# A change to a kernel

A Trainium2 kernel in raw Bass. Each change is traced through the code before it is run; then its result is given, and at the end why.

## The kernel

This version passes the check below. Parts that the changes do not touch are left out, as marked.

~~~python
from contextlib import ExitStack
import math
import concourse.bass as bass
from concourse import mybir
F32 = mybir.dt.float32
I32 = mybir.dt.int32
BF16 = mybir.dt.bfloat16
ALU = mybir.AluOpType
ACT = mybir.ActivationFunctionType
AX = mybir.AxisListType.X
P = 128
N_NODES = 3125
N_EDGES = 53125
D = 128
DEPTH = 5
RADIAL = 32
CUTOFF = 5.0
EPS = 1e-5
# ... lines 19 to 28 stand in the diff
TILES = -(-N_NODES // P)
SIZES = (3, 6, 6, 6, 4)
FIRST = tuple(sum(SIZES[:b]) for b in range(len(SIZES)))
BATCHES = len(SIZES)
assert sum(SIZES) == TILES and max(SIZES) * P <= 2 * 512
NPAD = TILES * P
TAIL = N_NODES - (TILES - 1) * P
MAX_PASSES = -(-N_NODES // WIN)
POOL_MEANS = (2, 3, 4)
POOL_BATCHES = (3, 4)
ROW2 = D + 4
def build(nc, a, out):
    ctx = ExitStack()
    with ctx:
        def sb(name, shape, dt=F32):
            return ctx.enter_context(nc.sbuf_tensor(name, shape, dt))
        def pb(name):
            return ctx.enter_context(nc.psum_tensor(name, [P, 2 * 512], F32))
# ... lines 47 to 52 stand in the diff
        ones_bf = sb("ones_bf", [P, P], BF16)
# ... lines 54 to 56 left out
        win = sb("win", [P, WIN])
        pass_i = sb("pass_i", [P, MAX_PASSES], I32)
# ... lines 59 to 65 stand in the diff
        c_t = sb("c_t", [P, GROUPS * CH])
        turns_i = sb("turns_i", [P, GROUPS * CH], I32)
        dst0 = sb("dst0", [P, GROUPS * CH])
        dst_rel = sb("dst_rel", [P, GROUPS * CH])
# ... lines 70 to 75 left out
        base_i = sb("base_i", [P, GROUPS], I32)
        span_max = sb("span_max", [P, 1])
# ... lines 78 to 103 stand in the diff
        mv = sb("mv", [P, TILES, 2])
# ... lines 105 to 111 left out
        w3T = sb("w3T", [P, D])
# ... lines 113 to 119 stand in the diff
        nfb1_l = sb("nfb1_l", [P, 1])
        fw2 = sb("fw2", [P, DEPTH, D])
        fb2 = sb("fb2", [P, DEPTH, D])
# ... lines 123 to 129 left out
        row_b = sb("row_b", [P, DEPTH, D])
        row_b_l = sb("row_b_l", [P, D])
        gate_w = sb("gate_w", [P, 2])
        gate_wb = sb("gate_wb", [P, P])
        gate_b = sb("gate_b", [P, 1])
# ... lines 135 to 142 stand in the diff
        x_loaded = [sem(f"x_loaded{b}") for b in range(BATCHES)]
# ... lines 144 to 151 left out
        windows_ps = sem("windows_ps")
# ... lines 153 to 164 stand in the diff
        sum_full = sem("sum_full")
        sum_free = sem("sum_free")
        gate_in = sem("gate_in")
        gate_full = sem("gate_full")
        filter_ready = sem("filter_ready")
# ... lines 170 to 180 stand in the diff
        mean_full = sem("mean_full")
# ... lines 182 to 203 left out
        score_full = sem("score_full")
# ... lines 205 to 212 stand in the diff
            return row.unsqueeze(1).broadcast_to([P, n, D])
# ... lines 214 to 230 left out
            def own(ins):
                ins.then_inc(done, 1)
                eng.wait_ge(done, 1)
                eng.sem_inc(done, -1)
# ... lines 235 to 289 left out
        with nc.Block() as block:
            @block.sync
            def _(sp):
                def load(dst, src, done=edges_loaded):
                    sp.dma_start(dst, src).then_inc(done, 16)
                full = (GROUPS - 1) * GROUP
                sp.wait_ge(pads_set, 1)
# ... lines 297 to 305 left out
                load(dst_row[GROUPS - 1:GROUPS, LAST:GROUP],
                     a["dst"][N_EDGES - (GROUP - LAST):N_EDGES].rearrange("(a e) -> a e", a=1))
# ... lines 308 to 322 stand in the diff
                load_weight(lin1[:, :, :], a["L1_gnn_lin1_w"].rearrange("l k d -> k l d"))
                load_weight(lin2[:, :, :], a["L1_gnn_lin2_w"].rearrange("l k d -> k l d"))
                for dst, src in ((fb2, "fb2"), (lb2, "lin2_b"), (ln_g, "ln_g"), (ln_b, "ln_b")):
                    load_weight(dst[:, :, :], a["L1_gnn_" + src].partition_broadcast(P))
                load_weight(ln_gT[:, :], a["L1_gnn_ln_g"].rearrange("l d -> d l"), turned=True)
# ... lines 328 to 335 stand in the diff
                for b in range(BATCHES):
# ... lines 337 to 347 left out
            def _(pool):
# ... lines 349 to 354 left out
                pool.affine_select(out=ident[:, :], in_=ident[:, :], compare_op=ALU.not_equal, fill=1.0,
                                   base=0, pattern=[[-1, P]], channel_multiplier=1).then_inc(consts_made, 1)
# ... lines 357 to 364 left out
            def _(dve):
# ... lines 366 to 369 left out
                dve.memset(w_e[:, :], 0.0).then_inc(pads_set, 1)
                dve.memset(ones[:, :], 1.0)
# ... lines 372 to 379 stand in the diff
                dve.tensor_copy(win[:, :], win_i[:, :])
# ... lines 381 to 386 left out
                    centring_ready(dve, b)
# ... lines 388 to 395 stand in the diff
                dve.tensor_copy(least_b[:, :], least[:, 0:1].broadcast_to([GROUPS, P]))
                dve.tensor_copy(span_b[:, :], most[:, 0:1].broadcast_to([GROUPS, P])).then_inc(spans_spread, 1)
# ... lines 398 to 405 left out
                dve.tensor_tensor(dst0_g, dst0_g, base0[:, :].unsqueeze(2).broadcast_to([P, GROUPS, CH]), ALU.subtract)
        with nc.Block() as block:
# ... lines 408 to 417 stand in the diff
                    n = SIZES[b] if b < BATCHES - 1 else SIZES[b] - 1
                    sp.dma_start(out[FIRST[b] * P:(FIRST[b] + n) * P, :].rearrange("(t p) d -> p t d", p=P),
                                 x[:, FIRST[b]:FIRST[b] + n, :]).then_inc(stored, 16)
                sp.dma_start(out[(TILES - 1) * P:N_NODES, :], x[0:TAIL, TILES - 1, :]).then_inc(stored, 16)
                sp.wait_ge(stored, 16 * (BATCHES + 1))
            @block.gpsimd
            def _(pool):
                n_pass = pool.value_load(passes_i[0:1, 0:1], min_val=1, max_val=MAX_PASSES)
                own = own_of(pool, pool_own)
                def gather(tab, width):
# ... lines 428 to 442 stand in the diff
                    for b in POOL_MEANS:
                        pool.tensor_tensor(pos[:, nodes(b)], agg[:, nodes(b)], deg[:, nodes(b)], ALU.mult).then_inc(mean_full, 1)
                gather(table, D)
                with pool.Fori(0, DEPTH - 1):
                    gather(table, D)
                    means()
                    for b in POOL_BATCHES:
# ... lines 450 to 452 left out
                        pool.tensor_tensor(part, part, over_tiles(row_b_l[:, :], SIZES[b]), ALU.add).then_inc(tab_full_pool, 1)
                gather(table, D)
                means()
                for b in range(BATCHES):
                    pool.wait_ge(normed, 1)
                    pool.sem_inc(normed, -1)
                    pool.tensor_tensor(tiles(y, b), tiles(y, b), over_tiles(ln_g[:, DEPTH - 1, :], SIZES[b]), ALU.mult).then_inc(gained, 1)
# ... lines 460 to 462 left out
            def _(pe):
                n_pass = pe.value_load(passes_i[0:1, 0:1], min_val=1, max_val=MAX_PASSES)
                def prepare_weights():
                    pe.wait_ge(loaded, 16 * N_LOADS)
                    pe.transpose(pA[:, 0:P], w0[:, :], ident[:, :])
                    pe.transpose(pB[:, 0:P], w3[:, :], ident[:, :]).then_inc(w_turned, 1)
                    pe.wait_ge(w_taken, 1)
                    pe.sem_inc(w_taken, -1)
                    for l in range(DEPTH):
                        pe.matmul(pA[:, l * D:(l + 1) * D], fb1_ln2[:, l, :], fw2[:, l, :], start=True, stop=True)
                        last = pe.matmul(pB[:, l * D:(l + 1) * D], neg_ln2[:, :], lin2[:, l, :], start=True, stop=True)
                    last.then_inc(sums_ps, 1)
                    pe.wait_ge(fold_in, 1)
                    pe.sem_inc(fold_in, -1)
                    for l in range(1, DEPTH):
# ... lines 478 to 535 stand in the diff
                            pe.wait_ge(ready, 1)
# ... lines 537 to 541 left out
                        for k in range(SIZES[b]):
                            to, at = ps[:, k * D:(k + 1) * D], agg[:, tile_nodes(b, k)]
                            mm = pe.transpose(to, at, ident[:, :]) if weights is None else \
                                pe.matmul(to, at, weights, start=True, stop=True)
                        mm.then_inc(lin_full, 1)
# ... lines 547 to 613 left out
                def source_scores(b):
# ... lines 615 to 620 left out
                    mm.then_inc(col_full, 1)
# ... lines 622 to 624 left out
                for b in range(BATCHES):
# ... lines 626 to 630 left out
                    for at in range(0, n, 512):
                        mm = pe.matmul(ps[:, at:min(at + 512, n)], gate_wb[:, :], yT[:, at:min(at + 512, n)],
                                       start=True, stop=True)
# ... lines 634 to 640 stand in the diff
                plain_edges()
# ... lines 642 to 645 left out
            def _(act):
                n_pass = act.value_load(passes_i[0:1, 0:1], min_val=1, max_val=MAX_PASSES)
                def own(ins):
                    ins.then_inc(act_own, 1)
# ... lines 650 to 673 stand in the diff
                    act.activation(dst, dst, ACT.Ln, bias=1.0).then_inc(full, 1)
                def turned(b, ps):
                    act.wait_ge(yT_ps, 1)
                    act.sem_inc(yT_ps, -1)
                    act.activation(node_work[:, nodes(b)], ps[:, 0:SIZES[b] * P], ACT.Copy).then_inc(yT_full, 1)
                def next_table(maps):
# ... lines 680 to 701 left out
                    if maps:
                        act.wait_ge(rstd_full, 1)
                        act.sem_inc(rstd_full, -1)
                        for b in POOL_BATCHES:
                            for k, t in enumerate(tiles_in(b)):
                                ins = act.activation(table_rows[:, t, 0:D], table_rows[:, t, 0:D], ACT.Copy,
                                                     scale=rstd[:, t:t + 1])
                            ins.then_inc(scaled, 1)
                    for b in range(BATCHES):
# ... lines 711 to 713 left out
                        else:
                            act.wait_ge(tab_full, 1)
# ... lines 716 to 732 stand in the diff
                guess_power(act, pos[:, :], deg[:, 0:NPAD], -1.0)
                with act.Fori(0, DEPTH - 1):
# ... lines 735 to 737 left out
                for b in range(BATCHES):
# ... lines 739 to 741 left out
                    act.activation(node_work[:, nodes(b)], node_work[:, nodes(b)], ACT.Ln, bias=1.0).then_inc(log_full, 1)
# ... lines 743 to 745 left out
                for b in range(BATCHES):
# ... lines 747 to 749 left out
                    ins.then_inc(normed, 1)
# ... lines 751 to 762 left out
                for b in range(BATCHES):
                    act.wait_ge(rows_full, 1)
                    act.sem_inc(rows_full, -1)
                    own(act.activation(score[:, nodes(b)], rows_ps[b % 2][:, 0:SIZES[b] * P], ACT.Copy))
# ... lines 767 to 777 stand in the diff
# ... lines 778 to 780 left out
            def _(dve):
                n_pass = dve.value_load(passes_i[0:1, 0:1], min_val=1, max_val=MAX_PASSES)
                def own(ins):
# ... lines 784 to 792 stand in the diff
                    dve.sem_inc(angle_full, 1)
                    dve.wait_ge(loaded, 16 * N_LOADS)
# ... lines 795 to 801 left out
                    dve.tensor_copy(w3T[:, :], pB[:, 0:P]).then_inc(w_taken, 1)
# ... lines 803 to 831 left out
                def next_pass():
# ... lines 833 to 945 stand in the diff
                    return tile[:, :].unsqueeze(2).broadcast_to([P, TILES, D])
# ... lines 947 to 961 left out
                for b in range(BATCHES):
                    part = tiles(table_rows, b)[:, :, 0:D]
                    dve.tensor_tensor(part, part, per_tile(rstd[:, cols(b)]), ALU.mult).then_inc(tab_full, 1)
# ... lines 965 to 1056 left out
                for b in range(BATCHES):
                    part = tiles(table_rows, b)
# ... lines 1059 to 1061 left out
                    dve.tensor_scalar(part[:, :, D:D + 1], rows_ps[b % 2][:, 0:SIZES[b]].unsqueeze(2), gate_b[:, 0:1], None,
                                      ALU.add).then_inc(tab_full, 1)
# ... lines 1064 to 1070 stand in the diff
                    for k, t in enumerate(tiles_in(b)):
                        ins = dve.scalar_tensor_tensor(x[:, t, :], turned_ps[b % 2][:, k * D:(k + 1) * D], dcol[:, t:t + 1],
# ... lines 1073 to 1106 left out
~~~

## The check

Each version is built for the chip and then run in the instruction-level simulator with its race detector on. The run must end, and the outputs must be finite and agree with the reference within bounds. A version can fail by a data race, a semaphore race, a deadlock, NaN or inf, wrong values, a read of memory that it has not written, or a refusal by the build. The simulator fills memory that was never written with NaN and refuses most reads of bytes that still belong to an earlier tile.

## Change 1, to the kernel above

~~~diff
--- before.py
+++ after.py
@@ -19,10 +19,12 @@
 LN2 = math.log(2.0)
 CH = 8
 GROUP = CH * P
-Q = 4
 GROUPS = -(-N_EDGES // GROUP)
-TURNS = GROUPS // Q
-assert GROUPS == TURNS * Q
+PAIRS = GROUPS // 2
+assert GROUPS == 2 * PAIRS
+HALF = CH // 2
+RING = 10
+BASIS_RING = 4
 LAST = N_EDGES - (GROUPS - 1) * GROUP
 LAST_P, LAST_J = LAST // CH, LAST % CH
 WIN = 80
@@ -47,6 +49,7 @@
         def sem(name):
             return ctx.enter_context(nc.semaphore(name))
         table = nc.dram_tensor("table", [NPAD, D], F32, kind="Internal").ap()
+        basis_d = nc.dram_tensor("basis_d", [P, PAIRS, 512], F32, kind="Internal").ap()
         table2 = nc.dram_tensor("table2", [NPAD, ROW2], F32, kind="Internal").ap()
         ident = sb("ident", [P, P])
         ones = sb("ones", [P, P])
@@ -59,7 +62,7 @@
         pass_at = sb("pass_at", [P, MAX_PASSES])
         offset_i = sb("offset_i", [P, 1], I32)
         neg_offset = sb("neg_offset", [P, 1])
-        src_i = sb("src_i", [P, (GROUPS + Q) * CH], I32)
+        src_i = sb("src_i", [P, GROUPS * CH], I32)
         dst_i = sb("dst_i", [P, GROUPS * CH], I32)
         w_e = sb("w_e", [P, GROUPS * CH])
         c_e = sb("c_e", [P, GROUPS * CH])
@@ -78,26 +81,25 @@
         pass_hit = sb("pass_hit", [P, MAX_PASSES])
         passes_f = sb("passes_f", [P, 1])
         passes_i = sb("passes_i", [P, 1], I32)
-        basis = sb("basis", [P, TURNS * GROUP])
-        staged_src = sb("staged_src", [P, Q, CH], I32)
-        rows = sb("rows", [P, Q, CH, ROW2])
+        basis = sb("basis", [P, BASIS_RING, 512])
+        staged_src = sb("staged_src", [P, RING, CH], I32)
+        rows = sb("rows", [P, RING, CH, ROW2])
         table_rows = rows[:, :, :, :].rearrange("p q j w -> p (q j) w")
         onehot = sb("onehot", [P, 2, CH, WIN], BF16)
         scatter = sb("scatter", [P, 2, CH, WIN])
-        gate = sb("gate", [P, CH, WIN])
-        work = sb("work", [P, 4, 2, 512])
-        slog = work[:, 0, :, :]
-        hidden = work[:, 1, :, :]
-        filt = work[:, 2, :, :]
-        msg = work[:, 3, :, :]
-        node_work = work[:, :, :, :].rearrange("p a h e -> p (a h e)")
-        pos = sb("pos", [P, NPAD])
+        gate = sb("gate", [P, 2, CH, WIN])
+        hidden = sb("hidden", [P, 4, 512])
+        msg = sb("msg", [P, 4, 2, 512])
+        raw = msg
+        node_work = msg[:, :, :, :].rearrange("p a h e -> p (a h e)")
+        pos_wide = sb("pos", [P, NPAD + WIN])
+        pos = pos_wide[:, 0:NPAD]
         x = sb("x", [P, TILES, D])
         y = sb("y", [P, TILES, D])
         agg = sb("agg", [P, NPAD + WIN])
         deg = sb("deg", [P, NPAD + WIN])
         dst_row = agg[0:GROUPS, 0:GROUP].bitcast(I32)
-        score = basis[:, 0:NPAD + WIN]
+        score = pos_wide[:, :]
         deg_col = sb("deg_col", [P, TILES])
         dcol = sb("dcol", [P, TILES])
         stats = sb("stats", [P, TILES, 6])
@@ -113,7 +115,7 @@
         b0 = sb("b0", [P, D])
         b3 = sb("b3", [P, D])
         fw1 = sb("fw1", [P, DEPTH, D])
-        fw1_q = sb("fw1_q", [P, Q, D])
+        fw1_l = sb("fw1_l", [P, D])
         fb1 = sb("fb1", [P, DEPTH])
         fb1_l = sb("fb1_l", [P, 1])
         nfb1 = sb("nfb1", [P, DEPTH])
@@ -135,8 +137,10 @@
         fb1_ln2, lnb_wide, glin = (pos[:, n * DEPTH * D:(n + 1) * DEPTH * D].rearrange("p (l d) -> p l d", d=D)
                                    for n in range(3))
         pA, pB, pC, pD = pb("pA"), pb("pB"), pb("pC"), pb("pD")
-        sum_ps = (pC[:, 0:WIN], pC[:, 512:512 + WIN])
-        deg_sum_ps = (pD[:, 0:WIN], pD[:, 512:512 + WIN])
+        hid_ps = (pA[:, 0:512], pA[:, 512:1024], pB[:, 0:512], pB[:, 512:1024])
+        filt_ps = (pC[:, 0:512], pC[:, 512:1024])
+        sum_ps = (pD[:, 0:WIN], pD[:, 512:512 + WIN])
+        deg_sum_ps = (pC[:, 0:WIN], pC[:, 512:512 + WIN])
         turned_ps = (pA, pB)
         rows_ps = (pC, pD)
         edges_loaded = sem("edges_loaded")
@@ -153,12 +157,14 @@
         w_turned = sem("w_turned")
         w_taken = sem("w_taken")
         sums_ps = sem("sums_ps")
-        basis_w = sem("basis_w")
+        raw_in = [sem(f"raw_in{n}") for n in range(4)]
+        basis_out = [sem(f"basis_out{n}") for n in range(BASIS_RING)]
+        basis_in = [sem(f"basis_in{n}") for n in range(BASIS_RING)]
         angle_full = sem("angle_full")
         sine_full = sem("sine_full")
-        gathers = [sem(f"gathers{q}") for q in range(Q)]
-        gathered = [sem(f"gathered{q}") for q in range(Q)]
-        staged = [sem(f"staged{q}") for q in range(Q)]
+        gathers = [sem(f"gathers{s}") for s in range(RING)]
+        gathered = [sem(f"gathered{s}") for s in range(RING)]
+        staged = [sem(f"staged{s}") for s in range(RING)]
         table_dma = sem("table_dma")
         table_ready = sem("table_ready")
         scatter_full = sem("scatter_full")
@@ -170,11 +176,12 @@
         bias_ready = sem("bias_ready")
         deg_full = sem("deg_full")
         deg_ps = sem("deg_ps")
-        hid_full = [sem(f"hid_full{h}") for h in range(2)]
-        slog_full = [sem(f"slog_full{h}") for h in range(2)]
-        ssp_full = [sem(f"ssp_full{h}") for h in range(2)]
-        filt_full = [sem(f"filt_full{h}") for h in range(2)]
-        msg_full = [sem(f"msg_full{h}") for h in range(2)]
+        hid_full = [sem(f"hid_full{n}") for n in range(4)]
+        slog_full = sem("slog_full")
+        ssp_full = sem("ssp_full")
+        filt_full = sem("filt_full")
+        filt_free = sem("filt_free")
+        msg_full = sem("msg_full")
         agg_whole = sem("agg_whole")
         stats_made = sem("stats_made")
         abs_full = sem("abs_full")
@@ -205,8 +212,12 @@
         tab_full = sem("tab_full")
         x_done = sem("x_done")
         stored = sem("stored")
-        def per_chunk(tile, at):
-            return tile[:, bass.ds(at, CH)].unsqueeze(2).broadcast_to([P, CH, WIN])
+        def strip(g, h):
+            return 2 * h + g % 2
+        def msg_of(g, h):
+            return msg[:, g % 4, h, :]
+        def per_chunk(tile, g):
+            return tile[:, g * CH:(g + 1) * CH].unsqueeze(2).broadcast_to([P, CH, WIN])
         def over_chunks(row):
             return row.unsqueeze(1).broadcast_to([P, CH, WIN])
         def over_tiles(row, n):
@@ -308,15 +319,13 @@
                 edges(dst_i, a["dst"])
                 edges(src_i, a["src"])
                 edges(w_e, a["edge_weight"])
-                load(src_i[:, GROUPS * CH:(GROUPS + Q) * CH].rearrange("p (g j) -> p g j", j=CH),
-                     a["src"][0:Q * GROUP].rearrange("(g p j) -> p g j", p=P, j=CH))
                 def load_weight(dst, src, turned=False):
                     sp.dma_start(dst, src, allow_slow_non_contiguous=turned).then_inc(loaded, 16)
                 load_weight(w0[:, :], a["L0_gnn_W"])
                 load_weight(w3[:, :], a["L3_gnn_W"])
                 load_weight(b0[:, :], a["L0_gnn_b"].partition_broadcast(P))
                 load_weight(b3[:, :], a["L3_gnn_b"].partition_broadcast(P))
-                for q in range(Q):
+                for q in range(4):
                     load_weight(fw1[q * RADIAL:(q + 1) * RADIAL, :, :], a["L1_gnn_fw1"].rearrange("l r d -> r l d"))
                 load_weight(fb1[:, :], a["L1_gnn_fb1"].rearrange("l d -> d l"), turned=True)
                 load_weight(fw2[:, :, :], a["L1_gnn_fw2"].rearrange("l k d -> k l d"))
@@ -328,8 +337,8 @@
                 load_weight(ln_bT[:, :], a["L1_gnn_ln_b"].rearrange("l d -> d l"), turned=True)
                 load_weight(gate_w[:, :], a["L2_gnn_gate_w"].rearrange("a (s d) -> d (a s)", d=D), turned=True)
                 load_weight(gate_b[:, :], a["L2_gnn_gate_b"].partition_broadcast(P))
-            N_EDGE_LOADS = 3 + 9 + 1
-            N_LOADS = 4 + Q + 4 + 4 + 4
+            N_EDGE_LOADS = 3 + 9
+            N_LOADS = 4 + 4 + 4 + 4 + 4
             @block.scalar
             def _(act):
                 act.wait_ge(x_pad_set, 1)
@@ -372,8 +381,6 @@
                 dve.memset(ones_bf[:, :], 1.0)
                 dve.memset(neg_ln2[:, :], -LN2)
                 dve.memset(one_dth[:, :], 1.0 / D)
-                dve.memset(fw1_q[:, :, :], 0.0)
-                dve.memset(basis[(Q - 1) * RADIAL:P, (TURNS - 1) * GROUP + LAST:TURNS * GROUP], 0.0)
                 dve.memset(deg[:, :], 0.0)
                 dve.memset(rows[:, :, :, D:ROW2], 0.0)
                 dve.wait_ge(consts_made, 1)
@@ -388,8 +395,8 @@
                 deviations(dve)
                 scaled_table(dve)
                 dve.wait_ge(edges_loaded, 16 * N_EDGE_LOADS)
-                for q in range(Q):
-                    dve.tensor_copy(staged_src[:, q, :], src_i[:, q * CH:(q + 1) * CH])
+                for s in range(RING):
+                    dve.tensor_copy(staged_src[:, s, :], src_i[:, s * CH:(s + 1) * CH])
                 dve.tensor_reduce(least[:, :], dst_row[:, :], AX, ALU.min)
                 own(dve.tensor_reduce(most[:, :], dst_row[:, :], AX, ALU.max))
                 own(dve.tensor_tensor(most[:, :], most[:, :], least[:, :], ALU.subtract))
@@ -408,10 +415,12 @@
             @block.sync
             def _(sp):
                 n_pass = sp.value_load(passes_i[0:1, 0:1], min_val=1, max_val=MAX_PASSES)
-                with sp.Fori(0, n_pass * ((DEPTH + 3) * TURNS)) as n:
-                    for q in range(Q):
-                        sp.wait_ge(gathers[q], n * (CH * 16) + CH * 16)
-                        sp.sem_inc(gathered[q], 1)
+                with sp.Fori(0, n_pass * (DEPTH + 3)) as n:
+                    for g in range(GROUPS):
+                        s = g % RING
+                        uses = len(range(s, GROUPS, RING))
+                        sp.wait_ge(gathers[s], n * (uses * CH * 16) + (g // RING + 1) * CH * 16)
+                        sp.sem_inc(gathered[s], 1)
                 for b in range(BATCHES):
                     sp.wait_ge(x_done, 1)
                     sp.sem_inc(x_done, -1)
@@ -428,15 +437,15 @@
                     pool.wait_ge(table_ready, 1)
                     pool.sem_inc(table_ready, -1)
                     with pool.Fori(0, n_pass):
-                        with pool.Fori(0, TURNS):
-                            for q in range(Q):
-                                pool.wait_ge(staged[q], 1)
-                                pool.sem_inc(staged[q], -1)
-                                for j in range(CH):
-                                    pool.indirect_dma_start(
-                                        out=rows[:, q, j, 0:width], out_offset=None, in_=tab[:, :],
-                                        in_offset=bass.IndirectOffsetOnAxis(ap=staged_src[:, q, j:j + 1], axis=0),
-                                    ).then_inc(gathers[q], 16)
+                        for g in range(GROUPS):
+                            s = g % RING
+                            pool.wait_ge(staged[s], 1)
+                            pool.sem_inc(staged[s], -1)
+                            for j in range(CH):
+                                pool.indirect_dma_start(
+                                    out=rows[:, s, j, 0:width], out_offset=None, in_=tab[:, :],
+                                    in_offset=bass.IndirectOffsetOnAxis(ap=staged_src[:, s, j:j + 1], axis=0),
+                                ).then_inc(gathers[s], 16)
                 def means():
                     pool.wait_ge(agg_whole, 1)
                     pool.sem_inc(agg_whole, -1)
@@ -478,58 +487,64 @@
                         pe.matmul(pA[:, l * D:(l + 1) * D], lnb_wide[:, l, :], lin1[:, l, :], start=True, stop=True)
                         last = pe.matmul(pB[:, l * D:(l + 1) * D], one_dth[:, :], glin[:, l, :], start=True, stop=True)
                     last.then_inc(fold_ps, 1)
-                def plain_edges(degrees=False):
+                def plain_edges(degrees=False, wait_rows=True):
                     with pe.Fori(0, n_pass):
-                        with pe.Fori(0, TURNS):
-                            for q in range(Q):
-                                pe.wait_ge(scatter_full, 1)
-                                pe.sem_inc(scatter_full, -1)
-                                pe.wait_ge(sum_free, 1)
-                                pe.sem_inc(sum_free, -1)
-                                if degrees:
-                                    for j in range(CH):
-                                        pe.matmul(deg_sum_ps[q % 2], ones_bf[:, :], onehot[:, q % 2, j, :],
-                                                  start=(j == 0), stop=(j == CH - 1))
+                        for g in range(GROUPS):
+                            pe.wait_ge(scatter_full, 1)
+                            pe.sem_inc(scatter_full, -1)
+                            pe.wait_ge(sum_free, 1)
+                            pe.sem_inc(sum_free, -1)
+                            if degrees:
                                 for j in range(CH):
-                                    mm = pe.matmul(sum_ps[q % 2], rows[:, q, j, 0:D], scatter[:, q % 2, j, :],
-                                                   start=(j == 0), stop=(j == CH - 1))
-                                mm.then_inc(sum_full, 1)
-                def hidden_units(i, q, h):
-                    pe.matmul(pA[:, h * 512:(h + 1) * 512], fw1_q[:, q, :],
-                              basis[:, bass.ds(i * GROUP + h, 512, 2)], start=True, stop=True).then_inc(hid_full[h], 1)
-                def conv_turn(l, i, last):
-                    for q in range(Q):
-                        for h in range(2):
-                            pe.wait_ge(ssp_full[h], 1)
-                            pe.sem_inc(ssp_full[h], -1)
-                            for c in range(CH // 2):
-                                mm = pe.matmul(pB[:, h * 512 + c * D:h * 512 + (c + 1) * D],
-                                               hidden[:, h, c:512:CH // 2], fw2[:, l, :], start=True, stop=True)
-                            mm.then_inc(filt_full[h], 1)
-                            if q < Q - 1:
-                                hidden_units(i, q + 1, h)
-                            elif not last:
-                                hidden_units(i + 1, 0, h)
-                        pe.wait_ge(scatter_full, 1)
-                        pe.sem_inc(scatter_full, -1)
-                        pe.wait_ge(sum_free, 1)
-                        pe.sem_inc(sum_free, -1)
-                        for h in range(2):
-                            pe.wait_ge(msg_full[h], 1)
-                            pe.sem_inc(msg_full[h], -1)
-                            for c in range(CH // 2):
-                                mm = pe.matmul(sum_ps[q % 2], msg[:, h, c * D:(c + 1) * D], scatter[:, q % 2, 2 * c + h, :],
-                                               start=(h == 0 and c == 0), stop=(h == 1 and c == CH // 2 - 1))
-                        mm.then_inc(sum_full, 1)
+                                    pe.matmul(deg_sum_ps[g % 2], ones_bf[:, :], onehot[:, g % 2, j, :],
+                                              start=(j == 0), stop=(j == CH - 1))
+                            if wait_rows:
+                                pe.wait_ge(gathered[g % RING], 1)
+                                pe.sem_inc(gathered[g % RING], -1)
+                            for j in range(CH):
+                                mm = pe.matmul(sum_ps[g % 2], rows[:, g % RING, j, 0:D], scatter[:, g % 2, j, :],
+                                               start=(j == 0), stop=(j == CH - 1))
+                            mm.then_inc(sum_full, 1)
+                def hidden_units(t):
+                    pe.wait_ge(basis_in[t % BASIS_RING], 16)
+                    pe.sem_inc(basis_in[t % BASIS_RING], -16)
+                    for n in (0, 2, 1, 3):
+                        at = slice(n * RADIAL, (n + 1) * RADIAL)
+                        pe.matmul(hid_ps[n], fw1_l[at, :], basis[at, t % BASIS_RING, :], start=True, stop=True)\
+                          .then_inc(hid_full[n], 1)
+                def filters(l, g):
+                    for h in range(2):
+                        pe.wait_ge(ssp_full, 1)
+                        pe.sem_inc(ssp_full, -1)
+                        pe.wait_ge(filt_free, 1)
+                        pe.sem_inc(filt_free, -1)
+                        for c in range(HALF):
+                            mm = pe.matmul(filt_ps[h][:, c * D:(c + 1) * D],
+                                           hidden[:, strip(g, h), c * P:(c + 1) * P], fw2[:, l, :], start=True, stop=True)
+                        mm.then_inc(filt_full, 1)
                 def conv_edges(l):
                     pe.wait_ge(filter_ready, 1)
                     pe.sem_inc(filter_ready, -1)
                     with pe.Fori(0, n_pass):
-                        for h in range(2):
-                            hidden_units(0, 0, h)
-                        with pe.Fori(0, TURNS - 1) as i:
-                            conv_turn(l, i, last=False)
-                        conv_turn(l, TURNS - 1, last=True)
+                        hidden_units(0)
+                        filters(l, 0)
+                        for g in range(GROUPS):
+                            if g + 1 < GROUPS:
+                                filters(l, g + 1)
+                                if g % 2 == 0 and g // 2 + 1 < PAIRS:
+                                    hidden_units(g // 2 + 1)
+                            pe.wait_ge(scatter_full, 1)
+                            pe.sem_inc(scatter_full, -1)
+                            pe.wait_ge(sum_free, 1)
+                            pe.sem_inc(sum_free, -1)
+                            for h in range(2):
+                                pe.wait_ge(msg_full, 1)
+                                pe.sem_inc(msg_full, -1)
+                                for c in range(HALF):
+                                    mm = pe.matmul(sum_ps[g % 2], msg_of(g, h)[:, c * D:(c + 1) * D],
+                                                   scatter[:, g % 2, HALF * h + c, :],
+                                                   start=(h == 0 and c == 0), stop=(h == 1 and c == HALF - 1))
+                            mm.then_inc(sum_full, 1)
                 def linear(weights, ready=None):
                     for b in range(BATCHES):
                         if ready is not None:
@@ -634,7 +649,7 @@
                     mm.then_inc(rows_full, 1)
                 pe.wait_ge(rows_free, 2)
                 pe.sem_inc(rows_free, -2)
-                plain_edges()
+                plain_edges(wait_rows=False)
                 linear(None)
                 pe.wait_ge(lin_free, 2)
                 pe.sem_inc(lin_free, -2)
@@ -650,24 +665,43 @@
                     act.wait_ge(act_own, 1)
                     act.sem_inc(act_own, -1)
                 def basis_of_edges():
-                    for q in range(Q):
-                        n = TURNS if q < Q - 1 else TURNS - 1
-                        act.dma_start(
-                            basis[q * RADIAL:(q + 1) * RADIAL, 0:n * GROUP].rearrange("r (i e) -> r i e", e=GROUP),
-                            a["edge_weight"][0:(GROUPS - 1) * GROUP]
-                            .rearrange("(i s e) -> i s e", s=1, e=GROUP)[q:(n - 1) * Q + q + 1:Q, 0, :]
-                            .partition_broadcast(RADIAL)).then_inc(basis_w, 16)
-                    act.dma_start(basis[(Q - 1) * RADIAL:P, (TURNS - 1) * GROUP:(TURNS - 1) * GROUP + LAST],
-                                  a["edge_weight"][(GROUPS - 1) * GROUP:N_EDGES].partition_broadcast(RADIAL))\
-                       .then_inc(basis_w, 16)
                     act.wait_ge(angle_full, 1)
                     act.sem_inc(angle_full, -1)
                     act.activation(c_t[:, :], c_e[:, :], ACT.Sin, scale=math.pi / (2 * CUTOFF)).then_inc(sine_full, 1)
                     act.preload_act_table_set("natural_log_exp_and_others")
-                    act.wait_ge(basis_w, 16 * (Q + 1))
-                    own(act.activation(basis[:, :], basis[:, :], ACT.Square, bias=neg_offset[:, 0:1]))
                     step = CUTOFF / (RADIAL - 1)
-                    own(act.activation(basis[:, :], basis[:, :], ACT.Exp, scale=-0.5 / (step * step)))
+                    def load_widths(t):
+                        for h in range(2):
+                            for g in (2 * t, 2 * t + 1):
+                                n = GROUP if g < GROUPS - 1 else LAST
+                                at = strip(g, h) * RADIAL
+                                act.dma_start(raw[at:at + RADIAL, t % 4, :, :].rearrange("r h e -> r (h e)")[:, 0:n],
+                                              a["edge_weight"][g * GROUP:g * GROUP + n].partition_broadcast(RADIAL))\
+                                   .then_inc(raw_in[t % 4], 16)
+                    for t in range(4):
+                        load_widths(t)
+                    for t in range(PAIRS):
+                        n = t % 4
+                        widths = raw[:, n, :, :].rearrange("r h e -> r (h e)")
+                        act.wait_ge(raw_in[n], 64)
+                        act.sem_inc(raw_in[n], -64)
+                        own(act.activation(widths, widths, ACT.Square, bias=neg_offset[:, 0:1]))
+                        if t >= BASIS_RING:
+                            act.wait_ge(basis_out[n], 16)
+                            act.sem_inc(basis_out[n], -16)
+                        for h in range(2):
+                            at = slice(h * 2 * RADIAL, (h + 1) * 2 * RADIAL)
+                            ins = act.activation(
+                                basis[at, n, :].rearrange("r (j p) -> r j p", p=P),
+                                widths[at, :].rearrange("r (p j) -> r j p", j=CH)[:, h * HALF:(h + 1) * HALF, :],
+                                ACT.Exp, scale=-0.5 / (step * step))
+                        own(ins)
+                        if t + 4 < PAIRS:
+                            load_widths(t + 4)
+                        act.dma_start(basis_d[:, t, :], basis[:, n, :]).then_inc(basis_out[n], 16)
+                    for n in range(BASIS_RING):
+                        act.wait_ge(basis_out[n], 16)
+                        act.sem_inc(basis_out[n], -16)
                 def softplus_log(dst, arg, full, **bias):
                     own(act.activation(dst, arg, ACT.Abs, **bias))
                     own(act.activation(dst, dst, ACT.Exp, scale=-1.0))
@@ -716,17 +750,21 @@
                             act.sem_inc(tab_full, -1)
                         write_table(act, table, D, b)
                     table_written(act)
+                def load_basis(t):
+                    act.dma_start(basis[:, t % BASIS_RING, :], basis_d[:, t, :]).then_inc(basis_in[t % BASIS_RING], 16)
                 def conv_edges():
                     act.wait_ge(bias_ready, 1)
                     act.sem_inc(bias_ready, -1)
                     with act.Fori(0, n_pass):
-                        with act.Fori(0, TURNS):
-                            for q in range(Q):
-                                for h in range(2):
-                                    act.wait_ge(hid_full[h], 1)
-                                    act.sem_inc(hid_full[h], -1)
-                                    softplus_log(slog[:, h, :], pA[:, h * 512:(h + 1) * 512], slog_full[h],
-                                                 bias=fb1_l[:, 0:1])
+                        for t in range(BASIS_RING):
+                            load_basis(t)
+                        for t in range(PAIRS):
+                            for n in (0, 2, 1, 3):
+                                act.wait_ge(hid_full[n], 1)
+                                act.sem_inc(hid_full[n], -1)
+                                if n == 3 and t + BASIS_RING < PAIRS:
+                                    load_basis(t + BASIS_RING)
+                                softplus_log(hidden[:, n, :], hid_ps[n], slog_full, bias=fb1_l[:, 0:1])
                 basis_of_edges()
                 next_table(maps=False)
                 guess_power(act, dcol[:, :], deg_col[:, :], -0.5)
@@ -767,11 +805,10 @@
                     act.sem_inc(rows_free, 1)
                 act.sem_inc(score_full, 1)
                 with act.Fori(0, n_pass):
-                    with act.Fori(0, TURNS):
-                        for q in range(Q):
-                            act.wait_ge(gate_in, 1)
-                            act.sem_inc(gate_in, -1)
-                            act.activation(gate[:, :, :], gate[:, :, :], ACT.Tanh).then_inc(gate_full, 1)
+                    for g in range(GROUPS):
+                        act.wait_ge(gate_in, 1)
+                        act.sem_inc(gate_in, -1)
+                        act.activation(gate[:, g % 2, :, :], gate[:, g % 2, :, :], ACT.Tanh).then_inc(gate_full, 1)
                 act.preload_act_table_set("natural_log_exp_and_others")
                 for b in range(BATCHES):
                     centre_relu(act, table_rows, b, centred)
@@ -784,9 +821,10 @@
                     ins.then_inc(dve_own, 1)
                     dve.wait_ge(dve_own, 1)
                     dve.sem_inc(dve_own, -1)
-                for q in range(Q):
-                    dve.sem_inc(staged[q], 1)
+                for s in range(RING):
+                    dve.sem_inc(staged[s], 1)
                 dve.sem_inc(sum_free, 2)
+                dve.sem_inc(filt_free, 2)
                 def prepare_weights():
                     own(dve.tensor_scalar(turns_i[:, :], w_e[:, :], 1.0 / (2 * CUTOFF), None, ALU.mult))
                     own(dve.scalar_tensor_tensor(c_e[:, :], turns_i[:, :], -2 * CUTOFF, w_e[:, :], ALU.mult, ALU.add))
@@ -833,113 +871,115 @@
                     dve.tensor_scalar(dst_rel[:, :], dst_rel[:, :], -float(WIN), None, ALU.add)
                     own(dve.tensor_scalar(base_f[:, :], base_f[:, :], float(WIN), float(NPAD), ALU.add, ALU.min))
                     own(dve.tensor_copy(base_i[:, :], base_f[:, :]))
-                def window_start(i, q):
-                    return dve.value_load(base_i[0:1, bass.ds(i * Q + q, 1)], min_val=0, max_val=NPAD)
-                def match(dst, at):
-                    return dve.tensor_tensor(dst, over_chunks(win[:, :]), per_chunk(dst_rel, at), ALU.is_equal)
-                def add_sums(i, q, base, degrees=False):
+                def window_start(g):
+                    return dve.value_load(base_i[0:1, g:g + 1], min_val=0, max_val=NPAD)
+                def match(dst, g):
+                    return dve.tensor_tensor(dst, over_chunks(win[:, :]), per_chunk(dst_rel, g), ALU.is_equal)
+                def weighted(g, weights):
+                    own(match(onehot[:, g % 2, :, :], g))
+                    return dve.tensor_tensor(scatter[:, g % 2, :, :], onehot[:, g % 2, :, :], per_chunk(weights, g), ALU.mult)
+                def stage(g):
+                    s = g % RING
+                    n = g + RING if g + RING < GROUPS else s
+                    dve.tensor_copy(staged_src[:, s, :], src_i[:, n * CH:(n + 1) * CH]).then_inc(staged[s], 1)
+                def rows_in(g):
+                    dve.wait_ge(gathered[g % RING], 1)
+                    dve.sem_inc(gathered[g % RING], -1)
+                def add_sums(g, degrees=False, rows_read=False):
                     dve.wait_ge(sum_full, 1)
                     dve.sem_inc(sum_full, -1)
-                    dve.tensor_copy(staged_src[:, q, :], src_i[:, bass.ds(i * (Q * CH) + (Q + q) * CH, CH)])\
-                       .then_inc(staged[q], 1)
+                    if rows_read:
+                        stage(g)
+                    base = window_start(g)
                     if degrees:
-                        dve.tensor_tensor(deg[:, bass.ds(base, WIN)], deg[:, bass.ds(base, WIN)], deg_sum_ps[q % 2], ALU.add)
-                    own(dve.tensor_tensor(agg[:, bass.ds(base, WIN)], agg[:, bass.ds(base, WIN)], sum_ps[q % 2], ALU.add))
+                        dve.tensor_tensor(deg[:, bass.ds(base, WIN)], deg[:, bass.ds(base, WIN)], deg_sum_ps[g % 2], ALU.add)
+                    own(dve.tensor_tensor(agg[:, bass.ds(base, WIN)], agg[:, bass.ds(base, WIN)], sum_ps[g % 2], ALU.add))
                     dve.sem_inc(sum_free, 1)
                 def last_sum():
                     dve.wait_ge(sum_free, 2)
                 def plain_edges(kind):
-                    def begin(i, q):
-                        at = i * (Q * CH) + q * CH
-                        pair, factors = onehot[:, q % 2, :, :], per_chunk(w_e, at)
-                        dve.wait_ge(gathered[q], 1)
-                        dve.sem_inc(gathered[q], -1)
+                    def build(g):
                         if kind == "count":
-                            match(scatter[:, q % 2, :, :], at).then_inc(scatter_full, 1)
-                        elif kind == "weight":
-                            own(match(pair, at))
-                            dve.tensor_tensor(scatter[:, q % 2, :, :], pair, factors, ALU.mult).then_inc(scatter_full, 1)
+                            match(scatter[:, g % 2, :, :], g).then_inc(scatter_full, 1)
                         else:
-                            dve.tensor_tensor(gate[:, :, :], over_chunks(score[:, bass.ds(window_start(i, q), WIN)]),
-                                              rows[:, q, :, D:D + 1].broadcast_to([P, CH, WIN]), ALU.add)\
+                            weighted(g, w_e).then_inc(scatter_full, 1)
+                    with dve.Fori(0, n_pass):
+                        build(0)
+                        build(1)
+                        for g in range(GROUPS):
+                            add_sums(g, degrees=(kind == "weight"), rows_read=True)
+                            if g + 2 < GROUPS:
+                                build(g + 2)
+                        next_pass()
+                    last_sum()
+                def gated_edges():
+                    with dve.Fori(0, n_pass):
+                        weighted(0, w_e)
+                        for g in range(GROUPS):
+                            s, now = g % RING, gate[:, g % 2, :, :]
+                            base = window_start(g)
+                            rows_in(g)
+                            dve.tensor_tensor(now, over_chunks(score[:, bass.ds(base, WIN)]),
+                                              rows[:, s, :, D:D + 1].broadcast_to([P, CH, WIN]), ALU.add)\
                                .then_inc(gate_in, 1)
-                            own(match(pair, at))
-                            own(dve.tensor_tensor(scatter[:, q % 2, :, :], pair, factors, ALU.mult))
-                    def finish(q):
-                        if kind == "gate":
+                            if g >= 1:
+                                add_sums(g - 1, rows_read=True)
+                            if g + 1 < GROUPS:
+                                own(weighted(g + 1, w_e))
                             dve.wait_ge(gate_full, 1)
                             dve.sem_inc(gate_full, -1)
-                            part = scatter[:, q % 2, :, :]
-                            own(dve.tensor_tensor(part, part, gate[:, :, :], ALU.mult))
-                            dve.sem_inc(scatter_full, 1)
-                    def turn(i, last):
-                        for q in range(Q):
-                            if q < Q - 1:
-                                begin(i, q + 1)
-                            elif not last:
-                                begin(i + 1, 0)
-                            add_sums(i, q, window_start(i, q), degrees=(kind == "weight"))
-                            if not (last and q == Q - 1):
-                                finish((q + 1) % Q)
-                    with dve.Fori(0, n_pass):
-                        begin(0, 0)
-                        finish(0)
-                        with dve.Fori(0, TURNS - 1) as i:
-                            turn(i, last=False)
-                        turn(TURNS - 1, last=True)
+                            part = scatter[:, g % 2, :, :]
+                            dve.tensor_tensor(part, part, now, ALU.mult).then_inc(scatter_full, 1)
+                        add_sums(GROUPS - 1, rows_read=True)
                         next_pass()
                     last_sum()
-                def softplus_rest(h):
-                    dve.wait_ge(slog_full[h], 1)
-                    dve.sem_inc(slog_full[h], -1)
-                    dve.scalar_tensor_tensor(hidden[:, h, :], pA[:, h * 512:(h + 1) * 512], nfb1_l[:, 0:1],
-                                             slog[:, h, :], ALU.max, ALU.add).then_inc(ssp_full[h], 1)
-                def conv_scatter(i, q):
-                    at = i * (Q * CH) + q * CH
-                    own(match(onehot[:, q % 2, :, :], at))
-                    dve.tensor_tensor(scatter[:, q % 2, :, :], onehot[:, q % 2, :, :], per_chunk(c_e, at), ALU.mult)\
-                       .then_inc(scatter_full, 1)
-                def conv_turn(l, i, last):
-                    for q in range(Q):
-                        for h in range(2):
-                            dve.wait_ge(filt_full[h], 1)
-                            dve.sem_inc(filt_full[h], -1)
-                            ins = dve.tensor_tensor(
-                                filt[:, h, :].rearrange("p (c d) -> p c d", d=D),
-                                pB[:, h * 512:(h + 1) * 512].rearrange("p (c d) -> p c d", d=D),
-                                over_tiles(fb2[:, l, :], CH // 2), ALU.add)
-                        own(ins)
-                        dve.wait_ge(gathered[q], 1)
-                        dve.sem_inc(gathered[q], -1)
-                        for h in range(2):
-                            dve.tensor_tensor(msg[:, h, :].rearrange("p (c d) -> p c d", d=D),
-                                              filt[:, h, :].rearrange("p (c d) -> p c d", d=D),
-                                              rows[:, q, h:CH:2, 0:D], ALU.mult).then_inc(msg_full[h], 1)
-                        if not (last and q == Q - 1):
-                            for h in range(2):
-                                softplus_rest(h)
-                            if q < Q - 1:
-                                conv_scatter(i, q + 1)
-                            else:
-                                conv_scatter(i + 1, 0)
-                        add_sums(i, q, window_start(i, q))
+                def softplus_rest(g):
+                    for h in range(2):
+                        n = strip(g, h)
+                        dve.wait_ge(slog_full, 1)
+                        dve.sem_inc(slog_full, -1)
+                        dve.scalar_tensor_tensor(hidden[:, n, :], hid_ps[n], nfb1_l[:, 0:1], hidden[:, n, :],
+                                                 ALU.max, ALU.add).then_inc(ssp_full, 1)
+                def take_filters(l, g):
+                    for h in range(2):
+                        dve.wait_ge(filt_full, 1)
+                        dve.sem_inc(filt_full, -1)
+                        dve.tensor_tensor(msg_of(g, h).rearrange("p (c d) -> p c d", d=D),
+                                          filt_ps[h].rearrange("p (c d) -> p c d", d=D),
+                                          over_tiles(fb2[:, l, :], HALF), ALU.add).then_inc(filt_free, 1)
+                def messages(g):
+                    for h in range(2):
+                        part = msg_of(g, h).rearrange("p (c d) -> p c d", d=D)
+                        dve.tensor_tensor(part, part, rows[:, g % RING, h * HALF:(h + 1) * HALF, 0:D], ALU.mult)\
+                           .then_inc(msg_full, 1)
                 def conv_edges(l, last):
-                    for q in range(Q):
-                        dve.tensor_copy(fw1_q[q * RADIAL:(q + 1) * RADIAL, q, :], fw1[q * RADIAL:(q + 1) * RADIAL, l, :])
+                    dve.tensor_copy(fw1_l[:, :], fw1[:, l, :])
                     dve.tensor_copy(nfb1_l[:, :], nfb1[:, bass.ds(l, 1)]).then_inc(filter_ready, 1)
                     own(dve.tensor_copy(fb1_l[:, :], fb1[:, bass.ds(l, 1)]))
                     dve.sem_inc(bias_ready, 1)
                     start_sums()
-                    if not last:
-                        dve.wait_ge(gathered[0], 1)
-                        own(dve.tensor_copy(row_b_l[:, :], row_b[:, l + 1, :]))
                     with dve.Fori(0, n_pass):
-                        for h in range(2):
-                            softplus_rest(h)
-                        conv_scatter(0, 0)
-                        with dve.Fori(0, TURNS - 1) as i:
-                            conv_turn(l, i, last=False)
-                        conv_turn(l, TURNS - 1, last=True)
+                        softplus_rest(0)
+                        softplus_rest(1)
+                        own(weighted(0, c_e))
+                        dve.sem_inc(scatter_full, 1)
+                        take_filters(l, 0)
+                        for g in range(GROUPS):
+                            rows_in(g)
+                            messages(g)
+                            stage(g)
+                            if g == 0 and not last:
+                                dve.tensor_copy(row_b_l[:, :], row_b[:, l + 1, :])
+                            if g + 1 < GROUPS:
+                                take_filters(l, g + 1)
+                            if g >= 1:
+                                add_sums(g - 1)
+                            if g + 2 < GROUPS:
+                                softplus_rest(g + 2)
+                            if g + 1 < GROUPS:
+                                own(weighted(g + 1, c_e))
+                                dve.sem_inc(scatter_full, 1)
+                        add_sums(GROUPS - 1)
                         next_pass()
                     last_sum()
                 def over_nodes(tile):
@@ -1064,7 +1104,7 @@
                 start_sums()
                 dve.wait_ge(score_full, 1)
                 dve.sem_inc(score_full, -1)
-                plain_edges("gate")
+                gated_edges()
                 for b in range(BATCHES):
                     dve.wait_ge(lin_full, 1)
                     dve.sem_inc(lin_full, -1)
~~~

### Trace

**Step 1. The diff in order.**
- Constants: GROUPS = 52, PAIRS = 26, HALF = 4, RING = 10, BASIS_RING = 4, LAST = 53125 - 51·1024 = 901. Q and TURNS go.
- `basis_d`: new DRAM tensor. `src_i` loses its extra turn.
- SBUF: `basis` shrinks to 4 × 512; `staged_src` and `rows` get ten slots, `gate` two, `hidden` four strips, `msg` four pairs of halves. `raw` and `node_work` alias `msg`; `score` moves to `pos_wide`; `fw1_l` replaces `fw1_q`.
- PSUM: `hid_ps` in pA and pB, `filt_ps` in pC, `sum_ps` in pD, `deg_sum_ps` in pC.
- Semaphores: `raw_in`, `basis_out`, `basis_in`, `filt_free`; single `slog_full`, `ssp_full`, `filt_full`, `msg_full`; rings of ten for `gathers`, `gathered`, `staged`.
- Loads: the extra source load goes, so edge loads are 12.
- Sync and Pool loops unroll 52 groups.
- PE, ACT and DVE edge loops are rewritten; `take_filters` and `messages` replace the `filt` buffer.

**Step 2. Space and `table_rows`.** `basis` drops by 45056 bytes per partition. `rows` grows by 25344, `gate` by 2560, `pos` by 320; `hidden` and `msg` together exceed the old `work` by 8192. The total falls. `table_rows` has 80 rows against 25 tiles, so it fits.

**Step 3. The gather ring.** Slots 0 and 1 are used six times per pass, the others five. Sync waits for `n * (uses * CH * 16) + (g // RING + 1) * CH * 16`: at n = 0, g = 0 this is 128; g = 10 gives 256; g = 50 gives 768; at n = 1, g = 0 it is 896. Each slot is filled by eight DMAs of 16, and the next eight need `staged`, which follows `gathered`. Do staging and use balance across passes? `stage(42)` has s = 2 and n = 2, `stage(50)` has s = 0 and n = 0, so the next pass finds groups 0 to 9. They balance.

**Step 4. Making the basis.** `load_widths` issues four DMAs per slot; the wait and decrement are 64, so all four have landed. Strip `2 * h + g % 2` matches the partition halves of the two Exp instructions. Edge p·8 + j goes to column j·128 + p, which is what `hidden[..., c * P:(c + 1) * P]` expects. For t = 25, columns 901 to 1023 of g = 51's strips are not loaded. Are they unwritten? Slot 1 held t = 21, so they are finite. Slot reuse from t = 4 waits on `basis_out[n]`, and t = 22 to 25 are drained afterwards. `own(ins)` precedes both the next width loads and the store.

**Step 5. Hidden units.** Each K = 32 matmul starts at partition 0, 32, 64 or 96, legal row tile starts, and each has its own PSUM bank, so different row tiles do not share one. Can pair 1 overwrite pA and pB early? `hidden_units(1)` follows `filters(l, 1)`, whose `ssp_full` waits complete all four strips of pair 0. `load_basis(t + 4)` follows all four `hid_full` waits. So both reuses are ordered.

**Step 6. Filters and sums.** `filt_free` starts at 2. `filters(l, 0)` takes both; `filters(l, 1)` waits for `take_filters(l, 0)`. DVE reaches that after its first two softplus groups and `weighted(0, c_e)`. At g = 0 PE waits for scatter and message 0; DVE supplies both without needing sum 0. `add_sums(0)` comes at g = 1, after messages 1, and two sum banks are free. At g = 51 no further filters are requested and `add_sums(51)` closes the pass. No cycle appears.

**Step 7. Reads of `msg` on DVE.** The old code wrote `filt` for both halves, then had `own(ins)`, then read `filt` into `msg`. That wait is removed. The new producer ends `ALU.add).then_inc(filt_free, 1)`, and the consumer is `dve.tensor_tensor(part, part, rows[...], ALU.mult)` on the same bytes. What orders them?

Middle trip, g = 20: `take_filters(l, 21)` is followed by `add_sums(19)`, which contains an `own`; after that completion, `messages(21)` runs. Ordered. Group 1: `take_filters(l, 1)` at g = 0 is followed by `own(weighted(1, c_e))`. Ordered. Group 51: `add_sums(49)` follows `take_filters(l, 51)`. Ordered.

Group 0: the stream is `own(weighted(0, c_e))`, `sem_inc(scatter_full)`, `take_filters(l, 0)`, `rows_in(0)`, `messages(0)`. The `own` is before the writes. `rows_in` waits for `gathered[0]`, incremented by Sync after the gather DMAs and unrelated to these additions. `filt_free` is awaited only by PE, and its return through `filt_full` is awaited in `take_filters(l, 1)`, after `messages(0)`. No wait covers msg slot 0.

**Step 8. Does queue order suffice for group 0?** The Trainium skill states that the DVE drain does not make a same-engine read-after-write safe without a semaphore. It also reports that one intervening DVE op removed the measured staleness, and here each half has exactly one op between writer and reader. That is a measurement, not a completion wait. The passing code waited with `own(ins)` for the same two-op spacing, and the new code owns its other short chains, such as `own(match(...))` in `weighted`. A detector working from semaphores sees a read and a rewrite unordered with the write.

**Step 9. Plain and gated edges.** In `plain_edges`, `build(g + 2)` follows `add_sums(g)`, so scatter and onehot reuse is safe. In `gated_edges`, `weighted(0, w_e)` lacks an outer `own`, but `own(weighted(1, w_e))` completes before the first multiply. The two gate slots are separated by `gate_full`.

**Step 10. Score padding and unseen lines.** Columns 3200 to 3279 of `pos_wide` have no visible writer. A read needs a window start above 3120; if destinations are sorted, the last group starts near 3070 and one pass suffices. The input body is left out. Other users of `node_work` during basis construction, and earlier PSUM readers, are also left out. The larger number of `value_load` sites is a build risk that the printed lines do not settle.

**Step 11. Forecast.** The leading fault is the group 0 prologue in `conv_edges`: `messages(0)` consumes `take_filters(l, 0)` without a completion wait, on every schedule and in the first convolution layer. A data race report is expected. Padding NaN and a builder limit rank lower, since they depend on hidden data or rules.

Verdict before the run: it fails with a data race (chance of passing: 27 in 100).

### Result

The version failed with a data race.

~~~text
RaceCondition: Single-core race (core 0)
READ(msg) without proper synchronization with prior op WRITE(msg) which is DVE instruction #481, but this READ is only synchronized with DVE instructions through #480.
Prior Instruction I-18832 : DVE TensorTensor out=[dt.float32@msg_set:[[4096, 128], [1, 512]]] in=[dt.float32@pC_set:[[1024, 128], [1, 512]], dt.float32@fb2_set:R[DVE_tmp_18833][[640, 128], [0, 4], [1, 128]]] op=AluOpType.add  update:S[filt_free]++1
Current Instruction I-18840 : DVE TensorTensor out=[dt.float32@msg_set:[[4096, 128], [1, 512]]] in=[dt.float32@msg_set:[[4096, 128], [1, 512]], dt.float32@rows_set:[[10560, 128], [132, 4], [1, 128]]] op=AluOpType.mult  update:S[msg_full]++1
~~~

## Trying a fix

Step 7 found this fault. WRITE(msg), DVE instruction #481, is the `ALU.add` of `take_filters(l, 0)`; READ(msg) is the `ALU.mult` of `messages(0)`. Synchronization through #480 ends at `own(weighted(0, c_e))`, one instruction too early. That wait must follow the additions, as it does for group 1.

~~~diff
--- before.py
+++ after.py
@@ -962,7 +962,7 @@
                         softplus_rest(0)
                         softplus_rest(1)
+                        take_filters(l, 0)
                         own(weighted(0, c_e))
                         dve.sem_inc(scatter_full, 1)
-                        take_filters(l, 0)
                         for g in range(GROUPS):
                             rows_in(g)
~~~

The completion wait of `weighted(0, c_e)` now follows both additions into `msg`, so `messages(0)` is ordered after them. No deadlock appears: PE runs `filters(l, 0)` before it waits for `scatter_full`, and needs only group 0's `ssp_full` and the two initial `filt_free` counts. No space or count changes. The remaining risk is a fault the first one hid, chiefly the columns of `score` past NPAD, which have no printed writer, or something in left-out lines. A pass is likelier than not. Chance of passing: 72 in 100.

The patched version passed the check.

The run confirms that group 0 lacked the wait, and that the moved lines bring no deadlock; the patched version was not run on a chip. The patch cures the fault with a real completion wait. It gives up building group 0's `scatter` ahead of the wait for its filters. "the two initial `filt_free` counts" holds only for the first pass of the first layer: later counts come from the preceding pass's or layer's `take_filters(l, 51)`.

## Why change 1 failed

The rule comes from the message and the Trainium skill's VectorE page: a same-engine read after write needs a wait or an explicit drain, and the automatic DRAIN after every DVE op is no substitute. Before the change, `own(ins)` after the `filt` writes met it for every group. The same page measured staleness gone with one intervening DVE op. Here each half has exactly one, so harm on a chip is unclear (not run).

The trace in hindsight. The forecast was right, and step 7 decided it.

Step 4 is false at "Edge p·8 + j goes to column j·128 + p". The Exp keeps four values of j per half, so the column is (j - 4h)·128 + p: j = 5, p = 0 goes to 128 of 512, not 640. The layout conclusion still holds.

The byte counts, gather counts and 901 recount correctly.

Step 10 rested on left-out input and on guesses. The patched version keeps the same score padding and the same `value_load` sites, so neither stopped the check.

To carry over. When a buffer's producer and consumer both sit on DVE and a change drops the `own` between them, check the prologue separately from the loop body: the wait that covers later trips may stand before the first write there.
